# A change to a kernel

A Trainium2 kernel in raw Bass. Each change is traced through the code before it is run; then its result is given, and at the end why.

## The inputs

The reference program's inputs, by name, type and shape:

~~~text
L0_attn_x: float32 [8, 512, 128]
L0_attn_time_maa_x: float32 [1, 1, 128]
L0_attn_time_maa: float32 [4, 1, 1, 128]
L0_attn_time_maa_w1: float32 [128, 128]
L0_attn_time_maa_w2: float32 [4, 128, 32]
L0_attn_time_decay: float32 [1, 1, 128]
L0_attn_time_decay_w1: float32 [64, 128]
L0_attn_time_decay_w2: float32 [128, 64]
L0_attn_time_aaaaa: float32 [1, 1, 128]
L0_attn_time_aaa_w1: float32 [16, 128]
L0_attn_time_aaa_w2: float32 [128, 16]
L0_attn_time_kkk_w1: float32 [16, 128]
L0_attn_time_kkk_w2: float32 [128, 16]
L0_attn_gate_w1: float32 [128, 128]
L0_attn_gate_w2: float32 [128, 128]
L0_attn_time_misc_a: float32 [1, 1, 128]
L0_attn_ma_w1: float32 [16, 128]
L0_attn_ma_w2: float32 [128, 16]
L0_attn_time_misc_k: float32 [1, 1, 128]
L0_attn_mk_w1: float32 [16, 128]
L0_attn_mk_w2: float32 [128, 16]
L0_attn_receptance: float32 [128, 128]
L0_attn_key_w: float32 [128, 128]
L0_attn_value: float32 [128, 128]
L0_attn_output: float32 [128, 128]
L0_attn_ln_w: float32 [128]
L0_attn_ln_b: float32 [128]
L0_attn_time_faaaa: float32 [128]
L0_ffn_Wr: float32 [48, 128]
L0_ffn_W1: float32 [48, 4, 128, 128]
L0_ffn_b1: float32 [48, 4, 128]
L0_ffn_W2: float32 [48, 4, 128, 32]
L0_ffn_b2: float32 [48, 4, 32]
L1_attn_Wq: float32 [256, 128]
L1_attn_Wk: float32 [256, 128]
L1_attn_Wv: float32 [128, 128]
L1_attn_Wo: float32 [128, 128]
L1_ffn_Wg: float32 [128, 8]
L1_ffn_W1: float32 [8, 128, 512]
L1_ffn_b1: float32 [8, 512]
L1_ffn_W2: float32 [8, 512, 128]
L1_ffn_b2: float32 [8, 128]
L2_attn_qkv_w: float32 [128, 384]
L2_attn_qkv_b: float32 [384]
L2_attn_out_w: float32 [128, 128]
L2_attn_out_b: float32 [128]
L2_attn_g_attn: float32 [128]
L2_attn_b_attn: float32 [128]
L2_attn_g1: float32 [128]
L2_attn_b1: float32 [128]
L2_attn_g2: float32 [128]
L2_attn_b2: float32 [128]
L2_attn_w_ctx: float32 [128, 128]
L2_attn_w_x: float32 [128, 128]
L2_attn_b_inl: float32 [128]
L2_attn_ff_w1: float32 [128, 512]
L2_attn_ff_b1: float32 [512]
L2_attn_ff_w2: float32 [512, 128]
L2_attn_ff_b2: float32 [128]
L2_ffn_w1_w: float32 [512, 128]
L2_ffn_w1_s: float32 [512]
L2_ffn_w2_w: float32 [512, 128]
L2_ffn_w2_s: float32 [512]
L2_ffn_h1_w: float32 [512, 512]
L2_ffn_h1_s: float32 [512]
L2_ffn_h2_w: float32 [512, 512]
L2_ffn_h2_s: float32 [512]
L2_ffn_w3_w: float32 [128, 512]
L2_ffn_w3_s: float32 [128]
L3_attn_W_in: float32 [128, 812]
L3_attn_W_out: float32 [256, 128]
L3_attn_dt_bias: float32 [4]
L3_attn_B_bias: float32 [4, 128]
L3_attn_C_bias: float32 [4, 128]
L3_attn_B_norm_w: float32 [128]
L3_attn_C_norm_w: float32 [128]
L3_attn_D: float32 [4]
L3_ffn_Wq: float32 [128, 128]
L3_ffn_Wk: float32 [128, 128]
L3_ffn_Wv: float32 [128, 128]
L3_ffn_Wo: float32 [128, 128]
L3_ffn_Wff: float32 [128, 128]
~~~

## The kernel

This version passes the check below. Parts that the changes do not touch are left out, as marked.

~~~python
from contextlib import ExitStack
import numpy as np
import concourse.bass as bass
from concourse import mybir
F32 = mybir.dt.float32
BF16 = mybir.dt.bfloat16
U32 = mybir.dt.uint32
I32 = mybir.dt.int32
ALU = mybir.AluOpType
ACT = mybir.ActivationFunctionType
AX = mybir.AxisListType
B, T, C = 8, 512, 128
# ... lines 13 to 16 left out
LANES = 2
def sems(nc, ctx, tag, names, lanes=1):
    made = {n: [nc.alloc_semaphore(f"{tag}_{n}{a}") for a in range(lanes)] for n in names.split()}
    ctx.callback(clear, nc, [s for lane in made.values() for s in lane])
    return made if lanes > 1 else {n: s[0] for n, s in made.items()}
# ... lines 22 to 24 left out
def norm_phase(nc, K, layer, src="X", dst="XN", gain=None, shift=None):
    X, XN, cst = K[src], K[dst], K["cst"]
    L = 4
    with ExitStack() as ctx:
        S = sems(nc, ctx, f"n{layer}", "mean cent sq var std rstd gained xn", L)
        ps = ctx.enter_context(nc.psum_tensor(f"n{layer}_ps", [128, 2 * L, T], F32))
# ... lines 31 to 57 left out
                    if gain is None:
                        v.tensor_tensor(XN[:, bass.ds((n + a) * T, T)], xc[:, a, :], sq[:, a, :],
                                        ALU.mult).then_inc(S["xn"][a], 1)
                        continue
                    v.scalar_tensor_tensor(out=xc[:, a, :], in0=xc[:, a, :], scalar=gain, in1=sq[:, a, :],
                                           op0=ALU.mult, op1=ALU.mult).then_inc(S["gained"][a], 1)
                    v.wait_ge(S["gained"][a], i + 1)
                    v.tensor_scalar(XN[:, bass.ds((n + a) * T, T)], xc[:, a, :], shift, None,
                                    ALU.add).then_inc(S["xn"][a], 1)
        @block.scalar
        def _(act):
            with act.Fori(0, B // L) as i:
                n = i * L
                for a in range(L):
                    act.wait_ge(S["cent"][a], i + 1)
                    act.wait_ge(S["xn"][a], i)
                    act.activation(sq[:, a, :], xc[:, a, :], ACT.Square).then_inc(S["sq"][a], 1)
                for a in range(L):
                    act.wait_ge(S["var"][a], i + 1)
                    act.activation(sq[:, a, :], ps[:, L + a, :], ACT.Ln,
                                   bias=cst("eps")).then_inc(S["std"][a], 1)
                for a in range(L):
                    act.wait_ge(S["std"][a], i + 1)
                    act.activation(sq[:, a, :], sq[:, a, :], ACT.Exp, scale=-0.5).then_inc(S["rstd"][a], 1)
M = T // 2
PAIRQ = 16
KK, PP, BB, KV, RR, VV, BON, GG, YV = 0, 2, 3, 5, 7, 9, 11, 13, 15
# ... lines 85 to 114 stand in the diff
                    v.wait_ge(S["xf"][a], i)
                    v.tensor_tensor(xp[:, a, M:T], x[:, 0], x[:, 1], ALU.subtract)
                    v.tensor_tensor(xp[:, a, 1:M], x[:, 1, 0:M - 1], x[:, 0, 1:M], ALU.subtract)
                    v.tensor_scalar(xp[:, a, 0:1], XN[:, bass.ds((i * LANES + a) * T, 1)], -1.0, None,
                                    ALU.mult).then_inc(S["diff"][a], 1)
                    v.wait_ge(S["diff"][a], i + 1)
# ... lines 121 to 237 stand in the diff
                    last.then_inc(S["delta"][a], 1)
                for a in range(LANES):
                    pe.wait_ge(S["xf"][a], i + 1)
                    pe.matmul(ps[:, a, 0, :], W("receptance"), xf[:, a, 0, :], start=True, stop=True)
                    pe.matmul(ps[:, a, 1, :], W("gate_w1"), xf[:, a, 0, :], start=True, stop=True)
                    pe.matmul(ps[0:64, a, 2, :], W("kkk_mk_w1"), xf[:, a, 2, :], start=True, stop=True)
                    pe.matmul(ps[:, a, 3, :], W("decay_aaa_ma_w1"), xf[:, a, 1, :],
# ... lines 245 to 263 stand in the diff
                    pe.wait_ge(S["a"][a], i + 1)
# ... lines 265 to 326 stand in the diff
    cst, Xt, Acc, IDX, WGT = K["cst"], K["Xt"], K["Acc"], K["IDX"], K["WGT"]
    w1d, w2d, b1d, b2d = K["A"]["e_w1"], K["A"]["e_w2"], K["A"]["e_b1"], K["A"]["e_b2"]
    Qd, Yd = K["Qd"], K["Yd"]
    H, N = 16, 8
    Qh = Qd.rearrange("q b (h n) t -> q (b h) n t", n=N)
    CP = 32
    IT = M // CP // LANES
    USED = VV + 2
    EL = E // IT
    EG = 3
    with ExitStack() as ctx:
        S = sems(nc, ctx, "rs", "loaded steps stored", LANES)
        zeroed = sems(nc, ctx, "rs", "zeroed")["zeroed"]
        chain = sems(nc, ctx, "rsc", "chain")["chain"]
        land = ctx.enter_context(nc.sbuf_tensor("rs_land", [128, LANES, USED, N, CP], F32))
        st = ctx.enter_context(nc.sbuf_tensor("rs_st", [128, 2, N, N], F32))
        sa = ctx.enter_context(nc.sbuf_tensor("rs_sa", [128, 2, N], F32))
        parts = ctx.enter_context(nc.sbuf_tensor("rs_parts", [128, 7, N, N], F32))
        yp = ctx.enter_context(nc.sbuf_tensor("rs_yp", [128, 2, N, N], F32))
        y = ctx.enter_context(nc.sbuf_tensor("rs_y", [128, LANES, N, 2, CP], F32))
        X = sems(nc, ctx, "ex", "w xg idx fetched tps xgt hps h yps y added", EL)
        biases = sems(nc, ctx, "exb", "biases")["biases"]
        tps = ctx.enter_context(nc.psum_tensor("ex_tps", [128, 2, T], F32))
        hps = ctx.enter_context(nc.psum_tensor("ex_hps", [128, EG, S4, CAP], F32))
        yps = ctx.enter_context(nc.psum_tensor("ex_yps", [128, 2, 512], F32))
        w1 = ctx.enter_context(nc.sbuf_tensor("ex_w1", [128, EL, S4, 128], F32))
        w2 = ctx.enter_context(nc.sbuf_tensor("ex_w2", [128, EL, S4, 32], F32))
        b1 = ctx.enter_context(nc.sbuf_tensor("ex_b1", [128, E * S4], F32))
# ... lines 355 to 365 left out
        def _(sp):
            sp.dma_start(b1[:], b1d).then_inc(biases, 16)
            with sp.Fori(0, IT) as i:
                for a in range(LANES):
# ... lines 370 to 372 left out
                    for group in groups(a):
                        for e in group:
                            sp.wait_ge(X["yps"][e], i)
                            sp.dma_start(w1[:, e], w1d[i * EL + e].rearrange("s d m -> d s m")).then_inc(X["w"][e], 16)
# ... lines 377 to 411 left out
        def _(pe):
            with pe.Fori(0, IT) as i:
                for group in groups(0) + groups(1):
                    for e in group:
# ... lines 416 to 427 left out
                        for s in range(S4):
                            last = pe.matmul(hps[:, e % EG, s, :], w1[:, e, s, :], xgt[:, e, :], start=True, stop=True)
# ... lines 430 to 444 left out
        def _(v):
            def wide(q, m, a):
# ... lines 447 to 453 left out
            with v.Fori(0, IT) as i:
                for a in range(LANES):
                    v.wait_ge(S["loaded"][a], 16 * USED * (i + 1))
                    v.wait_ge(S["stored"][a], 16 * i)
                    def outputs(m, before):
                        if before:
                            v.wait_ge(chain, before)
                        return v.tensor_tensor(yp[:], both(st[:, m % 2]), wide(RR, m, a), ALU.mult)
                    def sums(m):
                        return v.tensor_reduce(y[:, a, :, :, m].rearrange("p v e -> p e v"), yp[:], AX.X, ALU.add)
                    ORDER = "kkm decay sa vk outer ym sum ysum".split()
# ... lines 465 to 467 left out
                    for m in range(CP):
# ... lines 469 to 471 left out
                        v.tensor_tensor(parts[:, 0:2], both(now), wide(KK, m, a), ALU.mult).then_inc(chain, 1)
                        v.tensor_tensor(parts[:, 2], now, land[:, a, PP, :, m].unsqueeze(1).to_broadcast([128, N, N]),
# ... lines 474 to 476 left out
                        v.tensor_tensor(parts[:, 5:7], tall(land[:, a, VV:VV + 2, :, m]), wide(KV, m, a),
                                        ALU.mult).then_inc(chain, 1)
                        v.wait_ge(chain, done(m, "sa"))
                        v.tensor_tensor(parts[:, 3:5], tall(sa[:]), wide(BB, m, a), ALU.mult).then_inc(chain, 1)
# ... lines 481 to 494 left out
        def _(act):
            act.wait_ge(biases, 16)
            with act.Fori(0, IT) as i:
                for n, group in enumerate(groups(0) + groups(1)):
                    for e in group:
                        act.wait_ge(X["tps"][e], i + 1)
                        act.wait_ge(X["hps"][e], i)
                        act.activation(xgt[:, e, :], tps[:, e % 2, 0:CAP], ACT.Copy).then_inc(X["xgt"][e], 1)
                    for e in group:
# ... lines 504 to 508 left out
                        for s in range(S4):
                            last = act.activation(h[:, e % EG, s, :], hps[:, e % EG, s, :], ACT.Gelu,
                                                  bias=b1[:, bass.ds((i * EL + e) * S4 + s, 1)])
                        last.then_inc(X["h"][e], 1)
                    for e in group:
                        act.wait_ge(X["yps"][e], i + 1)
                        act.wait_ge(X["added"][e], 16 * i)
                        act.activation(ye[:, e, :], yps[:, e % 2, 0:C], ACT.Copy,
                                       scale=WGT[:, bass.ds(i * EL + e, 1)]).then_inc(X["y"][e], 1)
                    if n % 2:
                        a = n // 2
                        act.wait_ge(S["steps"][a], i + 1)
                        act.dma_start(Yd[:, :, :, bass.ds((i * LANES + a) * CP, CP)], y[:, a]).then_inc(S["stored"][a], 16)
            for a in range(LANES):
                act.wait_ge(S["stored"][a], 16 * IT)
def rwkv_out_phase(nc, K):
    SX, cst, W, Qd, Yd = K["SX"], K["cst"], K["w0"], K["Qd"], K["Yd"]
    Yv = Yd.rearrange("(b h) v e m -> b (h v) e m", b=B)
    L = 4
    IT = B // L
    with ExitStack() as ctx:
        S = sems(nc, ctx, "ro", "loaded whole mean cent sq var std rstd yn ynb yb o sps s", L)
        ps = ctx.enter_context(nc.psum_tensor("ro_ps", [128, L, 2, T], F32))
        y = ctx.enter_context(nc.sbuf_tensor("ro_y", [128, L, 3, T], F32))
        yv = ctx.enter_context(nc.sbuf_tensor("ro_yv", [128, L, M], F32))
# ... lines 534 to 536 left out
        def _(sp):
            with sp.Fori(0, IT) as i:
                for a in range(L):
                    sp.wait_ge(S["sps"][a], i)
                    sp.dma_start(y[:, a, 0, 1:M], Yv[i * L + a, :, 0, 0:M - 1]).then_inc(S["loaded"][a], 16)
                    sp.dma_start(y[:, a, 0, M:T], Yv[i * L + a, :, 1]).then_inc(S["loaded"][a], 16)
                    sp.dma_start(y[:, a, 1:3, :].rearrange("p q (e m) -> p (q e) m", e=2),
                                 Qd[BON:BON + 4, i * L + a].rearrange("q c t -> c q t")).then_inc(S["loaded"][a], 16)
                    sp.dma_start(yv[:, a, :], Qd[YV, i * L + a]).then_inc(S["loaded"][a], 16)
        @block.tensor
        def _(pe):
            with pe.Fori(0, IT) as i:
                for a in range(L):
                    pe.wait_ge(S["whole"][a], i + 1)
# ... lines 551 to 563 left out
        def _(act):
            with act.Fori(0, IT) as i:
                for a in range(L):
                    act.wait_ge(S["cent"][a], i + 1)
                    act.wait_ge(S["yn"][a], i)
                    act.activation(sq[:, a, :], y[:, a, 0, :], ACT.Square).then_inc(S["sq"][a], 1)
                for a in range(L):
                    act.wait_ge(S["var"][a], i + 1)
                    act.activation(sq[:, a, :], ps[:, a, 1, :], ACT.Ln, bias=cst("gn_eps")).then_inc(S["std"][a], 1)
                for a in range(L):
                    act.wait_ge(S["std"][a], i + 1)
                    act.activation(sq[:, a, :], sq[:, a, :], ACT.Exp, scale=-0.5).then_inc(S["rstd"][a], 1)
                for a in range(L):
                    act.wait_ge(S["sps"][a], i + 1)
                    act.activation(SX[:, bass.ds((i * L + a) * T, T)].rearrange("p (m e) -> p e m", e=2),
                                   ps[:, a, 0, :].rearrange("p (e m) -> p e m", e=2), ACT.Copy).then_inc(S["s"][a], 1)
        @block.vector
        def _(v):
            with v.Fori(0, IT) as i:
                for a in range(L):
                    v.wait_ge(S["loaded"][a], 64 * (i + 1))
                    v.tensor_copy(y[:, a, 0, 0:1], yv[:, a, 0:1])
                    v.tensor_tensor(y[:, a, 0, 1:M], y[:, a, 0, 1:M], yv[:, a, 1:M], ALU.add).then_inc(S["whole"][a], 1)
                for a in range(L):
                    v.wait_ge(S["mean"][a], i + 1)
                    v.wait_ge(S["whole"][a], i + 1)
# ... lines 590 to 599 left out
def route_phase(nc, K):
    XN, cst, W, Xt, Acc, LOG = K["XN"], K["cst"], K["w0"], K["Xt"], K["Acc"], K["LOG"]
    IT = B // 2
    Xv = Xt.rearrange("(b j p) c -> b p j c", p=128, j=NB)
    with ExitStack() as ctx:
        S = sems(nc, ctx, "rt", "xs logps logit tps tok stored", 2)
        P = sems(nc, ctx, "rtp", "zero zeroed blank")
# ... lines 607 to 626 left out
        def _(act):
            act.wait_ge(P["blank"], 1)
            with act.Fori(0, IT) as i:
                for a in range(2):
                    act.wait_ge(S["tps"][a], i)
                    act.activation(xs[:, a, :], XN[:, bass.ds((a * IT + i) * T, T)],
                                   ACT.Copy).then_inc(S["xs"][a], 1)
                for a in range(2):
                    act.wait_ge(S["logps"][a], i + 1)
                    act.activation(LOG[half(a), bass.ds(i * T, T)], lps[half(a), a, :],
                                   ACT.Copy).then_inc(S["logit"][a], 1)
        @block.vector
        def _(v):
            v.memset(LOG[32:64], 0.0).then_inc(P["blank"], 1)
            v.memset(zero[:], 0.0).then_inc(P["zero"], 1)
            with v.Fori(0, IT) as i:
                for a in range(2):
                    v.wait_ge(S["tps"][a], i + 1)
                    v.wait_ge(S["stored"][a], 16 * i)
                    v.tensor_copy(tok[:, a], tps[:, a]).then_inc(S["tok"][a], 1)
        @block.sync
        def _(sp):
            sp.wait_ge(P["zero"], 1)
            sp.dma_start(Acc.rearrange("(p r) c -> p (r c)", p=128), zero[:]).then_inc(P["zeroed"], 16)
            with sp.Fori(0, IT) as i:
                for a in range(2):
                    sp.wait_ge(S["tok"][a], i + 1)
                    sp.dma_start(Xv[a * IT + i], tok[:, a]).then_inc(S["stored"][a], 16)
            sp.wait_ge(P["zeroed"], 16)
            for a in range(2):
                sp.wait_ge(S["stored"][a], 16 * IT)
def best_eight(v, K, P, r):
    LOG, best, at, top, where = K["LOG"], K["BEST"], K["AT"], K["TOP"], K["WHERE"]
    eight = bass.ds(r * 8, 8)
    v.wait_ge(P["taken"], r)
    v.wait_ge(P["kept"], r)
    v.nop(nofuse=True)
    v.max(top[:], LOG[:]).then_inc(P["best"], 1)
    v.wait_ge(P["best"], r + 1)
    v.nop(nofuse=True)
    v.max_index(where[:], top[:], LOG[:]).then_inc(P["at"], 1)
    v.wait_ge(P["at"], r + 1)
    v.nop(nofuse=True)
    v.match_replace(LOG[:], top[:], LOG[:], -3.0e38).then_inc(P["taken"], 1)
    v.tensor_copy(best[:, eight], top[:])
    v.tensor_copy(at[:, eight], where[:]).then_inc(P["kept"], 1)
def choice_phase(nc, K):
    cst, IDX, WGT, best, at = K["cst"], K["IDX"], K["WGT"], K["BEST"], K["AT"]
    H = K["LOG"].shape[0]
    half = lambda a: slice(64 * a, 64 * a + E)
    with ExitStack() as ctx:
        P = sems(nc, ctx, "ch", "atf turned side flipped at2 val first diff gated rows neg e rsum w cols idx")
# ... lines 679 to 685 left out
        first = ctx.enter_context(nc.sbuf_tensor("ch_first", [128, E], F32))
        second = ctx.enter_context(nc.sbuf_tensor("ch_second", [128, E], F32))
        diff = ctx.enter_context(nc.sbuf_tensor("ch_diff", [128, E], F32))
# ... lines 689 to 705 left out
        def _(act):
            act.wait_ge(P["neg"], 1)
            act.activation(w[:], rps[:], ACT.Exp, bias=small[:, 0:1], accum_out=small[:, 1:2]).then_inc(P["e"], 1)
        @block.vector
        def _(v):
# ... lines 711 to 714 left out
            v.tensor_tensor(first[:], t[:, 0, half(0)], fps[:, 0, :], ALU.is_ge).then_inc(P["first"], 1)
# ... lines 716 to 718 left out
            v.tensor_tensor(diff[:], t[:, 1, half(0)], second[:], ALU.subtract).then_inc(P["diff"], 1)
            v.wait_ge(P["first"], 1)
# ... lines 721 to 732 left out
def collect_phase(nc, K):
    GX, cst, Acc = K["GX"], K["cst"], K["Acc"]
    Av = Acc.rearrange("(b j p) c -> b p j c", p=128, j=NB)
    with ExitStack() as ctx:
        S = sems(nc, ctx, "co", "loaded tps g", LANES)
# ... lines 738 to 763 left out
def choose_phase(nc, K):
    XN, cst, W, Sd, Gd = K["XN"], K["cst"], K["w1"], K["Sd"], K["Gd"]
    IT = B // LANES
    PER = 128 // E1
    with ExitStack() as ctx:
        S = sems(nc, ctx, "ch", "logps score", LANES)
        P = sems(nc, ctx, "chp", "out back thr0 cand count total keep thr gt need eqn off rank ok sel gate stored")
# ... lines 771 to 773 left out
        sc = ctx.enter_context(nc.sbuf_tensor("ch_sc", [128, NT // PER], F32))
# ... lines 775 to 848 left out
def ffn1_phase(nc, K):
    XN, GX, W, Gd = K["XN"], K["GX"], K["w1"], K["Gd"]
    F = 4
    with ExitStack() as ctx:
        S = sems(nc, ctx, "f1", "gates used x")
        H = sems(nc, ctx, "f1h", "ps act yps t", E1)
        w1 = ctx.enter_context(nc.sbuf_tensor("f1_w1s", [128, E1, F * 128], F32))
        w2 = ctx.enter_context(nc.sbuf_tensor("f1_w2s", [128, E1, F, C], F32))
# ... lines 857 to 861 left out
        HB = [sems(nc, ctx, f"f1b{f}", "ps act", E1) for f in range(F)]
# ... lines 863 to 899 left out
        def _(act):
            with act.Fori(0, B) as i:
                for e in range(E1):
# ... lines 903 to 906 left out
                    for f in range(F):
                        act.wait_ge(HB[f]["ps"][e], i + 1)
                        act.activation(h[:, e % 2, f, :], hps[:, f, :], ACT.Gelu,
                                       bias=W("ffb1")[:, e * F + f:e * F + f + 1]).then_inc(HB[f]["act"][e], 1)
# ... lines 911 to 926 left out
def inertia_phase(nc, K):
    XN, SX, cst, W = K["XN"], K["SX"], K["cst"], K["w2"]
    ITERS, F = 8, 4
    L = 4
    IT = B // L
    with ExitStack() as ctx:
        S = sems(nc, ctx, "in", "x2 v0 mean cent sq var std rstd gained n "
                 "x3 mean2 cent2 sq2 var2 std2 rstd2 gained2 n2 out", L)
        small = sems(nc, ctx, "inw", "w")["w"]
        R = sems(nc, ctx, "inr", "pre u t v xs", L)
        HF = sems(nc, ctx, "inf", "ps h used", L)
        ps = ctx.enter_context(nc.psum_tensor("in_ps", [128, L, 2, T], F32))
        sb = lambda name, *n: ctx.enter_context(nc.sbuf_tensor("in_" + name, [128, L, *n, T], F32))
# ... lines 940 to 989 left out
        def _(act):
            with act.Fori(0, IT) as i:
# ... lines 992 to 1014 left out
                for f in range(F):
                    for a in range(L):
# ... lines 1017 to 1021 left out
                        act.activation(h[:, a, f % 2, :], ps[:, a, 0, :], ACT.Gelu,
                                       bias=W("ff_b1")[:, f:f + 1]).then_inc(HF["h"][a], 1)
# ... lines 1024 to 1072 left out
def split_phase(nc, K, tag, src, wq, wk, wv, tiles, dim, bias=None, qscale=1.0):
# ... lines 1074 to 1077 left out
    with ExitStack() as ctx:
        S = sems(nc, ctx, tag, "xs vps v ones")
        U = [sems(nc, ctx, f"{tag}{a}", "ps f hi r1 mid lo stored", N) for a in range(1)][0]
        ps = ctx.enter_context(nc.psum_tensor(tag + "_ps", [128, N, T], F32))
        vps = ctx.enter_context(nc.psum_tensor(tag + "_vps", [128, NB, C], F32))
# ... lines 1083 to 1100 left out
        def _(act):
            with act.Fori(0, B) as i:
                for n in range(N):
                    act.wait_ge(U["ps"][n], i + 1)
                    act.wait_ge(U["r1"][n], i)
                    act.activation(f[:, n, :], ps[:, n, :], ACT.Identity, scale=qscale if n < tiles else 1.0,
                                   bias=0.0 if bias is None else bias[:, n:n + 1]).then_inc(U["f"][n], 1)
# ... lines 1108 to 1149 left out
GROUPS, GH = 4, 4
def open_bank(pe, K, bank):
    pe.matmul(bank, K["zero"][:, 0:128], K["zero"][:], start=True, stop=False, skip_group_check=True)
def causal_phase(nc, K, tag, dst, D, softmax):
    VA, Pd, cst, out = K["VA"], K["Pd"], K["cst"], K[dst]
# ... lines 1155 to 1160 left out
    with ExitStack() as ctx:
        S = sems(nc, ctx, tag, "ready count half vc sums vsum den rec num y")
        G = sems(nc, ctx, tag + "g", "blank loaded out va av placed", GROUPS)
        HD = sems(nc, ctx, tag + "h", "score power kept3 kept1", H)
        ps = ctx.enter_context(nc.psum_tensor(tag + "_ps", [128, 2, 3 * T], F32))
        O = ctx.enter_context(nc.psum_tensor(tag + "_o", [128, 2, T], F32))
        qs = ctx.enter_context(nc.sbuf_tensor(tag + "_qs", [128, GROUPS, GH, T], BF16))
# ... lines 1168 to 1257 left out
        def _(act):
            with act.Fori(0, B) as i:
                for h in range(H):
# ... lines 1261 to 1266 left out
                    act.activation(pw[:, h % BUF, 0:SPAN], ps[:, h % 2, 0:SPAN],
                                   ACT.Exp if softmax else ACT.Square, scale=SC[0],
                                   bias=0.0 if softmax else cst("rhalf")).then_inc(HD["power"][h], 1)
# ... lines 1270 to 1365 left out
def maxima_and_mlp_phase(nc, K):
    XN, GX, W = K["XN"], K["GX"], K["w2f"]
    F = 4
    STEPS = F + 4 * F + 2
    Pd, Md, cst = K["Pd"], K["Md"], K["cst"]
    H, D = GROUPS * GH, 8
    R = len(TERMS) * D
    LOADS = 16 * 2 * len(TERMS)
    with ExitStack() as ctx:
        S = sems(nc, ctx, "mx", "tps hi mid stored")
        G = sems(nc, ctx, "mxg", "loaded", GROUPS)["loaded"]
        U = sems(nc, ctx, "mxu", "far top", 3)
        M = sems(nc, ctx, "gm", "ops out")
        L = [sems(nc, ctx, f"gm{n}", "ps sb", F) for n in range(4)]
        ps = ctx.enter_context(nc.psum_tensor("mx_ps", [128, 3, T], F32))
# ... lines 1381 to 1386 left out
        qs = ctx.enter_context(nc.sbuf_tensor("mx_qs", [R, GROUPS, GH, T], BF16))
        ks = ctx.enter_context(nc.sbuf_tensor("mx_ks", [R, GROUPS, GH, T], BF16))
        mx = ctx.enter_context(nc.sbuf_tensor("mx_mx", [128, NB, H], F32))
# ... lines 1390 to 1481 left out
        def _(act):
            with act.Fori(0, B) as i:
                for f in range(F):
                    act.wait_ge(L[0]["ps"][f], i + 1)
                    act.wait_ge(L[3]["ps"][F - 1], i)
                    act.activation(h1[:, f, :], mps[:, 2 * f % F, :], ACT.Silu,
                                   scale=W("s1")[:, f:f + 1]).then_inc(L[0]["sb"][f], 1)
                for n, dst, sc in ((2, h1, "sh1"), (3, h2, "sh2")):
                    for f in range(F):
# ... lines 1491 to 1493 left out
                        act.activation(dst[:, f, :], mps[:, f, :], ACT.Gelu,
                                       scale=W(sc)[:, f:f + 1]).then_inc(L[n]["sb"][f], 1)
# ... lines 1496 to 1498 left out
def project_phase(nc, K, tag, name, w, bias=0.0):
    X = K[name]
    L = 4
    with ExitStack() as ctx:
        S = sems(nc, ctx, tag, "ps out", L)
        ps = ctx.enter_context(nc.psum_tensor(tag + "_ps", [128, L, T], F32))
# ... lines 1505 to 1513 left out
        def _(act):
            with act.Fori(0, B // L) as i:
                for a in range(L):
                    act.wait_ge(S["ps"][a], i + 1)
                    act.activation(X[:, bass.ds((i * L + a) * T, T)], ps[:, a, :], ACT.Identity,
                                   bias=bias).then_inc(S["out"][a], 1)
def column_attention_phase(nc, K):
    GX, VA, Pd, cst = K["GX"], K["VA"], K["Pd"], K["cst"]
    H, D = GROUPS * GH, 8
    R, M = 128, 32
# ... lines 1524 to 1526 left out
    with ExitStack() as ctx:
        G = sems(nc, ctx, "cag", "loaded out placed", GROUPS)
        U = sems(nc, ctx, "cau", "score top exp", NB)
        V = sems(nc, ctx, "cav", "value", BUF * NB)
        HD = sems(nc, ctx, "cah", "rz vz", H)
        S = sems(nc, ctx, "ca", "blank vs0")
        ps = ctx.enter_context(nc.psum_tensor("ca_ps", [128, NB, T], F32))
        O = ctx.enter_context(nc.psum_tensor("ca_o", [128, 2, T], F32))
        qs = ctx.enter_context(nc.sbuf_tensor("ca_qs", [R, 2, GH, T], BF16))
        ks = ctx.enter_context(nc.sbuf_tensor("ca_ks", [R, 2, GH, T], BF16))
        pw = ctx.enter_context(nc.sbuf_tensor("ca_pw", [128, BUF, NB, T], F32))
        mx = ctx.enter_context(nc.sbuf_tensor("ca_mx", [128, H, NB], F32))
# ... lines 1539 to 1605 left out
        def _(act):
            with act.Fori(0, B) as i:
                for h in range(H):
                    for jk in range(NB):
                        act.wait_ge(V["value"][h % BUF * NB + jk], i * (H // BUF) + h // BUF)
                        act.wait_ge(U["top"][jk], i * H + h + 1)
                        act.activation(pw[:, h % BUF, jk, :], ps[:, jk, :], ACT.Exp,
                                       bias=mx[:, h, jk:jk + 1], accum_out=z[:, h, jk:jk + 1]).then_inc(U["exp"][jk], 1)
# ... lines 1614 to 1647 left out
def l2_gelu_phase(nc, K):
    GX, cst, W = K["GX"], K["cst"], K["w3"]
    L = 4
    IT = B // L
    with ExitStack() as ctx:
        S = sems(nc, ctx, "lg", "z z1 sq ss std rs n w w1 sq2 ss2 std2 rs2 n2 out", L)
        ps = ctx.enter_context(nc.psum_tensor("lg_ps", [128, L, 2, T], F32))
# ... lines 1655 to 1678 left out
        def _(act):
            with act.Fori(0, IT) as i:
                for tag, src in (("", "z1"), ("2", "w1")):
# ... lines 1682 to 1684 left out
                    for a in range(L):
                        act.wait_ge(S["ss" + tag][a], i + 1)
                        act.activation(sq[:, a, :], ps[:, a, 1, :], ACT.Ln,
                                       bias=cst("tiny")).then_inc(S["std" + tag][a], 1)
# ... lines 1689 to 1706 left out
def ssm_rows_phase(nc, K):
    XN, cst, W, Rd, COL = K["XN"], K["cst"], K["w3a"], K["Rd"], K["COL"]
    HB = B * 4
    with ExitStack() as ctx:
        S = sems(nc, ctx, "sr", "ps z az ez lz sp a1 adt ell sub gam bd beta cps col stored sp2")
        ps = ctx.enter_context(nc.psum_tensor("sr_ps", [HB, 3, T], F32))
# ... lines 1713 to 1772 left out
def ssm_phase(nc, K):
    XN, SX, cst, W, Rd, COL = K["XN"], K["SX"], K["cst"], K["w3a"], K["Rd"], K["COL"]
# ... lines 1775 to 1778 left out
    with ExitStack() as ctx:
        S = sems(nc, ctx, "ss", "xs dx rows bcps ang angsb pj2 xt sq ms std rs norm at th n n1 c1 c2 clamp "
                 "sin abs cos cosm yz sps s z0 z0sb z1 z1sb")
        HD = sems(nc, ctx, "sh", "cps b0 t2 turned qk dd dec m1 m2 dm a y", H)
        ps = ctx.enter_context(nc.psum_tensor("ss_ps", [128, 8, T], F32))
        sb = lambda name, *n: ctx.enter_context(nc.sbuf_tensor("ss_" + name, [128, *n], F32))
# ... lines 1785 to 1789 left out
        mm, own = sb("mm", H, NB, 128), sb("own", NB, 128)
# ... lines 1791 to 2095 left out
    wide = lambda w: w.T.reshape(4, 128, -1).transpose(1, 0, 2).reshape(128, -1)
# ... lines 2097 to 2109 left out
    z, x, bb, cc, dt, aa, trap, ang = [w[:, o[n]:o[n + 1]] for n in range(8)]
# ... lines 2111 to 2183 left out
def update_phase(nc, K, layer, out=None):
    X, SX, GX = K["X"], K["SX"], K["GX"]
# ... lines 2186 to 2188 left out
        S = sems(nc, ctx, f"u{layer}", "gate prod added stored", 1)
# ... lines 2190 to 2227 left out
        K = {"A": A}
# ... lines 2229 to 2241 left out
        first = [weights(ctx, "cst"), (K["X"][:], A["x"])]
# ... lines 2243 to 2314 left out
    I = {n: _np.asarray(a) for n, a in inputs.items()}
# ... lines 2316 to 2334 left out
~~~

## The check

Each version is built for the chip and then run in the instruction-level simulator with its race detector on. The run must end, and the outputs must be finite and agree with the reference within bounds. A version can fail by a data race, a semaphore race, a deadlock, NaN or inf, wrong values, a read of memory that it has not written, or a refusal by the build. The simulator fills memory that was never written with NaN and refuses most reads of bytes that still belong to an earlier tile. The race detector takes semaphore waits and drains, with what follows from them, as order. Queue order serves between TensorE's matmuls and transposes, except in the row-tile case below; on another engine it does not order a compute instruction's write after an earlier compute instruction's read, whatever the distance. It also counts as data races, when nothing orders them, two engines on one PSUM bank and 32-partition quadrant, reads included; two matmuls from different row tiles of one tiling mode into one bank and quadrant; and two Pool instructions in which different Q7 cores both read or both write the same 16 partitions, the cores being counted from each operand's start partition. A wait on an engine's compute instruction covers its earlier compute instructions. Most reads of SBUF or PSUM bytes last written under another tensor's name are refused, padding included.

## Change 1, to the kernel above

~~~diff
--- before.py
+++ after.py
@@ -85,30 +85,45 @@
 def rwkv_pre_phase(nc, K):
     XN, cst, W, Qd = K["XN"], K["cst"], K["w0"], K["Qd"]
     with ExitStack() as ctx:
-        S = sems(nc, ctx, "rp", "dots mm wide pairw corr pairs bb diff xxx mixps mix delta xf lowps lowr low hips hev kksq z "
+        S = sems(nc, ctx, "rp", "dots mm wide pairw corr pairs bb kv diff xxx mixps mix delta xf lowps low hips hev kksq z "
                  "lateps a ma mk nrm az ez lz w ew wm km f1 f2 k2 kn rn kkn b vps v k3 rk bonps q stored", LANES)
         ps = ctx.enter_context(nc.psum_tensor("rp_ps", [128, LANES, 4, T], F32))
         sb = lambda name, n: ctx.enter_context(nc.sbuf_tensor("rp_" + name, [128, LANES, n, T], F32))
         xp = ctx.enter_context(nc.sbuf_tensor("rp_xp", [128, LANES, T], F32))
         xf = sb("xf", 4)
-        t = sb("t", 6)
-        ew = sb("ew", 1)
-        q = ctx.enter_context(nc.sbuf_tensor("rp_q", [128, LANES, PAIRQ, M], F32))
+        z = sb("z", 1)
+        ts = [sb(f"t{n}", 5) for n in range(2)]
+        ews = [sb(f"ew{n}", 1) for n in range(2)]
+        tile = ctx.enter_context(nc.sbuf_tensor("rp_q", [128, LANES, PAIRQ, M], F32))
+        lent = [K[n][:].rearrange("p (s m) -> p s m", m=M) for n in ("SX", "GX")]
+        qs = [[tile[:, 0], tile[:, 1]], lent]
         P = sems(nc, ctx, "rpp", "best at taken kept")
         block = ctx.enter_context(nc.Block())
         IT = B // LANES
         ROUNDS = CAP // 8 // IT
         def halves(i, a):
             return XN[:, bass.ds((i * LANES + a) * T, T)].rearrange("p (m e) -> p e m", e=2)
-        def whole(a, first):
-            return q[:, a, first:first + 2, :].rearrange("p e m -> p (e m)")
+        def buffers(i):
+            return ts[i % 2], ews[i % 2], qs[i % 2]
+        def whole(tile, first):
+            return tile[:, first:first + 2, :].rearrange("p e m -> p (e m)")
         def split(tile):
             return tile.rearrange("p (e m) -> p e m", e=2)
         def twice(half):
             return half.unsqueeze(1).to_broadcast([128, 2, M])
         @block.vector
         def _(v):
-            with v.Fori(0, IT) as i:
+            def correct(i):
+                t, ew, q = buffers(i)
+                for a in range(LANES):
+                    v.wait_ge(S["dots"][a], i + 1)
+                    v.wait_ge(S["bb"][a], i + 1)
+                    v.wait_ge(S["v"][a], i + 1)
+                    v.tensor_tensor(split(t[:, a, 2, :]), split(ps[:, a, 2, :]), twice(q[a][:, KK]), ALU.mult)
+                    v.tensor_tensor(t[:, a, 3, 0:M], ps[:, a, 3, 0:M], q[a][:, BB + 1], ALU.mult)
+                    v.tensor_tensor(q[a][:, YV], ps[:, a, 3, M:T], q[a][:, VV], ALU.mult).then_inc(S["corr"][a], 1)
+            for i in range(IT):
+                t, ew, q = buffers(i)
                 for a in range(LANES):
                     x = halves(i, a)
                     v.wait_ge(S["rk"][a], i)
@@ -121,117 +136,124 @@
                     v.wait_ge(S["mixps"][a], i)
                     v.wait_ge(S["ew"][a], i)
                     v.wait_ge(S["wm"][a], i)
-                    v.scalar_tensor_tensor(out=split(t[:, a, 0, :]), in0=split(xp[:, a, :]), scalar=W("maa_x"), in1=x,
+                    v.scalar_tensor_tensor(out=split(z[:, a, 0, :]), in0=split(xp[:, a, :]), scalar=W("maa_x"), in1=x,
                                            op0=ALU.mult, op1=ALU.add).then_inc(S["xxx"][a], 1)
                 best_eight(v, K, P, i * ROUNDS)
+                if i:
+                    correct(i - 1)
                 for a in range(LANES):
                     x = halves(i, a)
                     v.wait_ge(S["delta"][a], i + 1)
-                    v.wait_ge(S["pairs"][a], i)
+                    if i:
+                        v.wait_ge(S["pairs"][a], i - 1)
                     for f in range(4):
-                        last = v.scalar_tensor_tensor(out=t[:, a, 1 + f, :], in0=ps[:, a, f, :],
+                        last = v.scalar_tensor_tensor(out=t[:, a, f, :], in0=ps[:, a, f, :],
                                                       scalar=W("maa")[:, f:f + 1], in1=xp[:, a, :],
                                                       op0=ALU.add, op1=ALU.mult)
                     last.then_inc(S["f1"][a], 1)
                     v.wait_ge(S["f1"][a], 2 * i + 1)
                     for f in range(4):
-                        last = v.tensor_tensor(split(xf[:, a, f, :]), split(t[:, a, 1 + f, :]), x, ALU.add)
+                        last = v.tensor_tensor(split(xf[:, a, f, :]), split(t[:, a, f, :]), x, ALU.add)
                     last.then_inc(S["xf"][a], 1)
-                for a in range(LANES):
-                    v.wait_ge(S["lowps"][a], i + 1)
-                    v.wait_ge(S["stored"][a], 16 * i)
-                    v.tensor_copy(whole(a, RR), ps[:, a, 0, :]).then_inc(S["lowr"][a], 1)
                 best_eight(v, K, P, i * ROUNDS + 1)
                 for a in range(LANES):
                     v.wait_ge(S["hips"][a], i + 1)
-                    v.tensor_copy(whole(a, GG), ps[:, a, 0, :])
-                    v.tensor_copy(whole(a, KV), ps[:, a, 1, :])
-                    v.tensor_scalar(t[:, a, 0, :], ps[:, a, 3, :], W("decay"), None,
+                    if i:
+                        v.wait_ge(S["stored"][a], 16 * (i - 1))
+                    v.tensor_scalar(z[:, a, 0, :], ps[:, a, 3, :], W("decay"), None,
                                     ALU.add).then_inc(S["z"][a], 1)
-                    v.tensor_copy(whole(a, KK), ps[:, a, 2, :]).then_inc(S["hev"][a], 1)
+                    v.tensor_copy(whole(q[a], KK), ps[:, a, 2, :]).then_inc(S["hev"][a], 1)
                 best_eight(v, K, P, i * ROUNDS + 2)
+                best_eight(v, K, P, i * ROUNDS + 3)
                 for a in range(LANES):
                     v.wait_ge(S["lz"][a], i + 1)
-                    v.scalar_tensor_tensor(out=t[:, a, 0, :], in0=t[:, a, 0, :], scalar=0.0, in1=t[:, a, 1, :],
+                    v.scalar_tensor_tensor(out=z[:, a, 0, :], in0=z[:, a, 0, :], scalar=0.0, in1=t[:, a, 0, :],
                                            op0=ALU.min, op1=ALU.subtract).then_inc(S["w"][a], 1)
                     v.wait_ge(S["mk"][a], i + 1)
                     v.wait_ge(S["w"][a], i + 1)
-                    v.scalar_tensor_tensor(out=t[:, a, 2, :], in0=t[:, a, 0, :], scalar=-0.5, in1=t[:, a, 5, :],
+                    v.scalar_tensor_tensor(out=t[:, a, 1, :], in0=z[:, a, 0, :], scalar=-0.5, in1=t[:, a, 4, :],
                                            op0=ALU.add, op1=ALU.mult).then_inc(S["wm"][a], 1)
-                    v.scalar_tensor_tensor(out=t[:, a, 1, :], in0=t[:, a, 4, :], scalar=-1.0, in1=t[:, a, 3, :],
+                    v.scalar_tensor_tensor(out=t[:, a, 0, :], in0=t[:, a, 3, :], scalar=-1.0, in1=t[:, a, 2, :],
                                            op0=ALU.add, op1=ALU.mult).then_inc(S["f1"][a], 1)
                     v.wait_ge(S["f1"][a], 2 * i + 2)
-                    v.tensor_tensor(t[:, a, 1, :], t[:, a, 4, :], t[:, a, 1, :],
+                    v.tensor_tensor(t[:, a, 0, :], t[:, a, 3, :], t[:, a, 0, :],
                                     ALU.subtract).then_inc(S["f2"][a], 1)
                     v.wait_ge(S["f2"][a], i + 1)
-                    v.tensor_tensor(whole(a, KV), whole(a, KV), t[:, a, 1, :],
+                    v.wait_ge(S["kv"][a], i + 1)
+                    v.tensor_tensor(whole(q[a], KV), whole(q[a], KV), t[:, a, 0, :],
                                     ALU.mult).then_inc(S["k2"][a], 1)
                     v.wait_ge(S["km"][a], i + 1)
                     v.wait_ge(S["k2"][a], i + 1)
-                    v.tensor_tensor(whole(a, KV), whole(a, KV), t[:, a, 2, :],
+                    v.tensor_tensor(whole(q[a], KV), whole(q[a], KV), t[:, a, 1, :],
                                     ALU.mult).then_inc(S["k3"][a], 1)
                     v.wait_ge(S["rn"][a], i + 1)
-                    v.tensor_tensor(whole(a, KK), whole(a, KK), xf[:, a, 1, :],
+                    v.tensor_tensor(whole(q[a], KK), whole(q[a], KK), xf[:, a, 1, :],
                                     ALU.mult).then_inc(S["kkn"][a], 1)
                     v.wait_ge(S["kkn"][a], i + 1)
-                    v.scalar_tensor_tensor(out=whole(a, BB), in0=whole(a, KK), scalar=-1.0, in1=t[:, a, 3, :],
+                    v.scalar_tensor_tensor(out=whole(q[a], BB), in0=whole(q[a], KK), scalar=-1.0, in1=t[:, a, 2, :],
                                            op0=ALU.mult, op1=ALU.mult).then_inc(S["bb"][a], 1)
                     v.wait_ge(S["k3"][a], i + 1)
-                    v.scalar_tensor_tensor(out=t[:, a, 1, :], in0=whole(a, RR), scalar=W("faaaa"),
-                                           in1=whole(a, KV), op0=ALU.mult, op1=ALU.mult).then_inc(S["rk"][a], 1)
-                    v.wait_ge(S["vps"][a], i + 1)
-                    v.tensor_copy(whole(a, VV), ps[:, a, 0, :]).then_inc(S["v"][a], 1)
+                    v.scalar_tensor_tensor(out=t[:, a, 0, :], in0=whole(q[a], RR), scalar=W("faaaa"),
+                                           in1=whole(q[a], KV), op0=ALU.mult, op1=ALU.mult).then_inc(S["rk"][a], 1)
                     v.wait_ge(S["v"][a], i + 1)
                     v.wait_ge(S["bonps"][a], i + 1)
-                    v.tensor_tensor(whole(a, BON), ps[:, a, 1, :], whole(a, VV),
+                    v.tensor_tensor(whole(q[a], BON), ps[:, a, 1, :], whole(q[a], VV),
                                     ALU.mult).then_inc(S["q"][a], 1)
-                best_eight(v, K, P, i * ROUNDS + 3)
-                for a in range(LANES):
-                    v.wait_ge(S["dots"][a], i + 1)
-                    v.wait_ge(S["bb"][a], i + 1)
-                    v.tensor_tensor(split(t[:, a, 3, :]), split(ps[:, a, 2, :]), twice(q[:, a, KK]), ALU.mult)
-                    v.tensor_tensor(t[:, a, 4, 0:M], ps[:, a, 3, 0:M], q[:, a, BB + 1], ALU.mult)
-                    v.tensor_tensor(q[:, a, YV], ps[:, a, 3, M:T], q[:, a, VV], ALU.mult).then_inc(S["corr"][a], 1)
+            correct(IT - 1)
         @block.gpsimd
         def _(g):
-            with g.Fori(0, IT) as i:
-                for a in range(LANES):
-                    carried = q[:, a, KK + 1:RR + 1:RR - KK - 1, :]
+            for i in range(IT):
+                t, ew, q = buffers(i)
+                for a in range(LANES):
+                    carried = q[a][:, KK + 1:RR + 1:RR - KK - 1, :]
                     w0, w1 = ew[:, a, 0, 0:M], ew[:, a, 0, M:T]
                     g.wait_ge(S["kkn"][a], i + 1)
-                    g.wait_ge(S["lowr"][a], i + 1)
+                    g.wait_ge(S["low"][a], i + 1)
                     g.wait_ge(S["bb"][a], i + 1)
                     g.wait_ge(S["f2"][a], i + 1)
                     g.wait_ge(S["wm"][a], i + 1)
-                    g.wait_ge(S["corr"][a], i)
-                    g.tensor_tensor(split(t[:, a, 4, :]), twice(q[:, a, BB]), carried, ALU.mult)
+                    g.tensor_tensor(split(t[:, a, 3, :]), twice(q[a][:, BB]), carried, ALU.mult)
                     g.wait_ge(S["k3"][a], i + 1)
-                    g.tensor_tensor(split(t[:, a, 5, :]), twice(q[:, a, KV]), carried, ALU.mult).then_inc(S["mm"][a], 1)
+                    g.tensor_tensor(split(t[:, a, 4, :]), twice(q[a][:, KV]), carried, ALU.mult).then_inc(S["mm"][a], 1)
                     g.wait_ge(S["ew"][a], i + 1)
-                    g.tensor_tensor(split(t[:, a, 2, :]), twice(w0), carried, ALU.mult).then_inc(S["wide"][a], 1)
-                    g.tensor_tensor(q[:, a, PP], w0, w1, ALU.mult)
+                    g.tensor_tensor(split(t[:, a, 1, :]), twice(w0), carried, ALU.mult).then_inc(S["wide"][a], 1)
+                    g.tensor_tensor(q[a][:, PP], w0, w1, ALU.mult)
                     g.wait_ge(S["mm"][a], i + 1)
                     g.wait_ge(S["rk"][a], i + 1)
-                    g.tensor_tensor(q[:, a, BB], q[:, a, BB], w1, ALU.mult)
-                    g.tensor_tensor(q[:, a, KV], q[:, a, KV], w1, ALU.mult).then_inc(S["pairw"][a], 1)
+                    g.tensor_tensor(q[a][:, BB], q[a][:, BB], w1, ALU.mult)
+                    g.tensor_tensor(q[a][:, KV], q[a][:, KV], w1, ALU.mult).then_inc(S["pairw"][a], 1)
+                for a in range(LANES):
                     g.wait_ge(S["corr"][a], i + 1)
                     g.wait_ge(S["wide"][a], i + 1)
                     g.wait_ge(S["pairw"][a], i + 1)
                     g.wait_ge(S["rk"][a], i + 1)
-                    g.tensor_tensor(q[:, a, KK + 1], t[:, a, 2, 0:M], t[:, a, 3, 0:M], ALU.add)
-                    g.tensor_tensor(q[:, a, RR, 0:M - 1], t[:, a, 2, M + 1:T], t[:, a, 3, M + 1:T], ALU.add)
-                    g.tensor_tensor(q[:, a, KV], q[:, a, KV], t[:, a, 4, 0:M], ALU.add).then_inc(S["pairs"][a], 1)
+                    g.tensor_tensor(q[a][:, KK + 1], t[:, a, 1, 0:M], t[:, a, 2, 0:M], ALU.add)
+                    g.tensor_tensor(q[a][:, RR, 0:M - 1], t[:, a, 1, M + 1:T], t[:, a, 2, M + 1:T], ALU.add)
+                    g.tensor_tensor(q[a][:, KV], q[a][:, KV], t[:, a, 3, 0:M], ALU.add).then_inc(S["pairs"][a], 1)
         @block.tensor
         def _(pe):
-            with pe.Fori(0, IT) as i:
+            def dots(i):
+                t, ew, q = buffers(i)
+                for a in range(LANES):
+                    pe.wait_ge(S["mm"][a], i + 1)
+                    pe.wait_ge(S["nrm"][a], i + 1)
+                    pe.wait_ge(S["mk"][a], i + 1)
+                    for n in range(2):
+                        last = pe.matmul(ps[:, a, 2 + n, :], cst("headsum"), t[:, a, 3 + n, :], start=True, stop=True)
+                    last.then_inc(S["dots"][a], 1)
+            for i in range(IT):
+                t, ew, q = buffers(i)
                 for a in range(LANES):
                     pe.wait_ge(S["xxx"][a], i + 1)
                     pe.wait_ge(S["q"][a], i)
+                    pe.wait_ge(S["v"][a], i)
+                    pe.matmul(ps[:, a, 0, :], W("maa_w1"), z[:, a, 0, :],
+                              start=True, stop=True).then_inc(S["mixps"][a], 1)
+                if i:
+                    dots(i - 1)
+                for a in range(LANES):
+                    pe.wait_ge(S["mix"][a], i + 1)
                     pe.wait_ge(S["corr"][a], i)
-                    pe.matmul(ps[:, a, 0, :], W("maa_w1"), t[:, a, 0, :],
-                              start=True, stop=True).then_inc(S["mixps"][a], 1)
-                for a in range(LANES):
-                    pe.wait_ge(S["mix"][a], i + 1)
                     for f in range(4):
                         r = slice(32 * f, 32 * f + 32)
                         last = pe.matmul(ps[:, a, f, :], W("maa_w2")[r, :], xf[r, a, 0, :], start=True, stop=True)
@@ -245,19 +267,19 @@
                               start=True, stop=True).then_inc(S["lowps"][a], 1)
                 for a in range(LANES):
                     pe.wait_ge(S["low"][a], i + 1)
-                    pe.wait_ge(S["lowr"][a], i + 1)
-                    pe.matmul(ps[:, a, 0, :], W("gate_w2"), t[:, a, 1, :], start=True, stop=True)
+                    pe.matmul(ps[:, a, 0, :], W("gate_w2"), t[:, a, 0, :], start=True, stop=True)
                     pe.matmul(ps[:, a, 1, :], W("key_w"), xf[:, a, 2, :], start=True, stop=True)
                     pe.matmul(ps[:, a, 2, :], W("key_w"), xf[:, a, 2, :], start=True, stop=False)
-                    pe.matmul(ps[:, a, 2, :], W("kkk_w2"), t[0:32, a, 2, :], start=False, stop=True)
-                    pe.matmul(ps[:, a, 3, :], W("decay_w2"), t[0:64, a, 3, :],
+                    pe.matmul(ps[:, a, 2, :], W("kkk_w2"), t[0:32, a, 1, :], start=False, stop=True)
+                    pe.matmul(ps[:, a, 3, :], W("decay_w2"), t[0:64, a, 2, :],
                               start=True, stop=True).then_inc(S["hips"][a], 1)
                 for a in range(LANES):
                     pe.wait_ge(S["hev"][a], i + 1)
+                    pe.wait_ge(S["kv"][a], i + 1)
                     pe.wait_ge(S["kksq"][a], i + 1)
-                    pe.matmul(ps[:, a, 0, :], W("aaa_w2")[64:96, :], t[64:96, a, 3, :], start=True, stop=True)
-                    pe.matmul(ps[:, a, 1, :], W("ma_w2")[96:128, :], t[96:128, a, 3, :], start=True, stop=True)
-                    pe.matmul(ps[:, a, 3, :], W("mk_w2")[32:64, :], t[32:64, a, 2, :], start=True, stop=True)
+                    pe.matmul(ps[:, a, 0, :], W("aaa_w2")[64:96, :], t[64:96, a, 2, :], start=True, stop=True)
+                    pe.matmul(ps[:, a, 1, :], W("ma_w2")[96:128, :], t[96:128, a, 2, :], start=True, stop=True)
+                    pe.matmul(ps[:, a, 3, :], W("mk_w2")[32:64, :], t[32:64, a, 1, :], start=True, stop=True)
                     pe.matmul(ps[:, a, 2, :], cst("headsum"), xf[:, a, 0, :],
                               start=True, stop=True).then_inc(S["lateps"][a], 1)
                 for a in range(LANES):
@@ -265,62 +287,67 @@
                     pe.matmul(ps[:, a, 0, :], W("value"), xf[:, a, 3, :],
                               start=True, stop=True).then_inc(S["vps"][a], 1)
                     pe.wait_ge(S["rk"][a], i + 1)
-                    pe.matmul(ps[:, a, 1, :], cst("headsum"), t[:, a, 1, :],
+                    pe.matmul(ps[:, a, 1, :], cst("headsum"), t[:, a, 0, :],
                               start=True, stop=True).then_inc(S["bonps"][a], 1)
-                for a in range(LANES):
-                    pe.wait_ge(S["mm"][a], i + 1)
-                    pe.wait_ge(S["nrm"][a], i + 1)
-                    pe.wait_ge(S["mk"][a], i + 1)
-                    for n in range(2):
-                        last = pe.matmul(ps[:, a, 2 + n, :], cst("headsum"), t[:, a, 4 + n, :], start=True, stop=True)
-                    last.then_inc(S["dots"][a], 1)
+            dots(IT - 1)
         @block.scalar
         def _(act):
-            with act.Fori(0, IT) as i:
+            for i in range(IT):
+                t, ew, q = buffers(i)
                 for a in range(LANES):
                     act.wait_ge(S["mixps"][a], i + 1)
                     act.wait_ge(S["vps"][a], i)
                     act.activation(xf[:, a, 0, :], ps[:, a, 0, :], ACT.Tanh).then_inc(S["mix"][a], 1)
                 for a in range(LANES):
                     act.wait_ge(S["lowps"][a], i + 1)
-                    act.activation(t[:, a, 1, :], ps[:, a, 1, :], ACT.Tanh)
-                    act.activation(t[0:32, a, 2, :], ps[0:32, a, 2, :], ACT.Tanh)
-                    act.activation(t[32:64, a, 2, :], ps[32:64, a, 2, :], ACT.Copy)
-                    act.activation(t[0:64, a, 3, :], ps[0:64, a, 3, :], ACT.Tanh)
-                    act.activation(t[64:128, a, 3, :], ps[64:128, a, 3, :], ACT.Copy).then_inc(S["low"][a], 1)
-                for a in range(LANES):
+                    if i:
+                        act.wait_ge(S["stored"][a], 16 * (i - 1))
+                    act.activation(whole(q[a], RR), ps[:, a, 0, :], ACT.Copy)
+                    act.activation(t[:, a, 0, :], ps[:, a, 1, :], ACT.Tanh)
+                    act.activation(t[0:32, a, 1, :], ps[0:32, a, 2, :], ACT.Tanh)
+                    act.activation(t[32:64, a, 1, :], ps[32:64, a, 2, :], ACT.Copy)
+                    act.activation(t[0:64, a, 2, :], ps[0:64, a, 3, :], ACT.Tanh)
+                    act.activation(t[64:128, a, 2, :], ps[64:128, a, 3, :], ACT.Copy).then_inc(S["low"][a], 1)
+                for a in range(LANES):
+                    act.wait_ge(S["hips"][a], i + 1)
+                    act.activation(whole(q[a], GG), ps[:, a, 0, :], ACT.Copy)
+                    act.activation(whole(q[a], KV), ps[:, a, 1, :], ACT.Copy).then_inc(S["kv"][a], 1)
                     act.wait_ge(S["hev"][a], i + 1)
-                    act.activation(xf[:, a, 0, :], whole(a, KK), ACT.Square).then_inc(S["kksq"][a], 1)
+                    act.activation(xf[:, a, 0, :], ps[:, a, 2, :], ACT.Square).then_inc(S["kksq"][a], 1)
                 for a in range(LANES):
                     act.wait_ge(S["lateps"][a], i + 1)
-                    act.activation(t[:, a, 3, :], ps[:, a, 0, :], ACT.Sigmoid, bias=W("aaaaa")).then_inc(S["a"][a], 1)
-                    act.activation(t[:, a, 4, :], ps[:, a, 1, :], ACT.Sigmoid, bias=W("misc_a"))
-                    act.activation(t[:, a, 5, :], ps[:, a, 3, :], ACT.Sigmoid, bias=W("misc_k")).then_inc(S["mk"][a], 1)
+                    act.activation(t[:, a, 2, :], ps[:, a, 0, :], ACT.Sigmoid, bias=W("aaaaa")).then_inc(S["a"][a], 1)
+                    act.activation(t[:, a, 3, :], ps[:, a, 1, :], ACT.Sigmoid, bias=W("misc_a"))
+                    act.activation(t[:, a, 4, :], ps[:, a, 3, :], ACT.Sigmoid, bias=W("misc_k")).then_inc(S["mk"][a], 1)
                 for a in range(LANES):
                     act.activation(xf[:, a, 1, :], ps[:, a, 2, :], ACT.Ln, bias=cst("tiny")).then_inc(S["nrm"][a], 1)
                 for a in range(LANES):
                     act.wait_ge(S["z"][a], i + 1)
-                    act.activation(t[:, a, 1, :], t[:, a, 0, :], ACT.Abs).then_inc(S["az"][a], 1)
+                    act.activation(t[:, a, 0, :], z[:, a, 0, :], ACT.Abs).then_inc(S["az"][a], 1)
                     act.wait_ge(S["az"][a], i + 1)
-                    act.activation(t[:, a, 1, :], t[:, a, 1, :], ACT.Exp, scale=-1.0).then_inc(S["ez"][a], 1)
+                    act.activation(t[:, a, 0, :], t[:, a, 0, :], ACT.Exp, scale=-1.0).then_inc(S["ez"][a], 1)
                     act.wait_ge(S["nrm"][a], i + 1)
                     act.activation(xf[:, a, 1, :], xf[:, a, 1, :], ACT.Exp, scale=-0.5).then_inc(S["rn"][a], 1)
                     act.wait_ge(S["ez"][a], i + 1)
-                    act.activation(t[:, a, 1, :], t[:, a, 1, :], ACT.Ln, bias=1.0).then_inc(S["lz"][a], 1)
+                    act.activation(t[:, a, 0, :], t[:, a, 0, :], ACT.Ln, bias=1.0).then_inc(S["lz"][a], 1)
                 for a in range(LANES):
                     act.wait_ge(S["w"][a], i + 1)
-                    act.wait_ge(S["pairs"][a], i)
-                    act.activation(ew[:, a, 0, :], t[:, a, 0, :], ACT.Exp, bias=cst("mhalf")).then_inc(S["ew"][a], 1)
+                    if i:
+                        act.wait_ge(S["pairs"][a], i - 1)
+                    act.activation(ew[:, a, 0, :], z[:, a, 0, :], ACT.Exp, bias=cst("mhalf")).then_inc(S["ew"][a], 1)
                     act.wait_ge(S["wm"][a], i + 1)
-                    act.activation(t[:, a, 2, :], t[:, a, 2, :], ACT.Exp).then_inc(S["km"][a], 1)
+                    act.activation(t[:, a, 1, :], t[:, a, 1, :], ACT.Exp).then_inc(S["km"][a], 1)
+                    act.wait_ge(S["vps"][a], i + 1)
+                    act.activation(whole(q[a], VV), ps[:, a, 0, :], ACT.Copy).then_inc(S["v"][a], 1)
         @block.sync
         def _(sp):
-            with sp.Fori(0, IT) as i:
+            for i in range(IT):
+                t, ew, q = buffers(i)
                 for a in range(LANES):
                     sp.wait_ge(S["q"][a], i + 1)
                     sp.wait_ge(S["corr"][a], i + 1)
                     sp.wait_ge(S["pairs"][a], i + 1)
-                    sp.dma_start(Qd[:, i * LANES + a].rearrange("q c t -> c q t"), q[:, a]).then_inc(S["stored"][a], 16)
+                    sp.dma_start(Qd[:, i * LANES + a].rearrange("q c t -> c q t"), q[a]).then_inc(S["stored"][a], 16)
             for a in range(LANES):
                 sp.wait_ge(S["stored"][a], 16 * IT)
 def scan_and_experts_phase(nc, K):
~~~

### Trace

1. Hunks in order.
 - Setup: `lowr` is dropped and `kv` added. `t` (6 slots) becomes `ts` (2 x 5 slots) plus a shared `z`. `ew` is doubled. `q` becomes `qs`: even trips use `rp_q`, odd trips use SX (lane 0) and GX (lane 1). `correct(i)` is a function.
 - Vector: the Fori is unrolled over IT = 8/2 = 4. `correct(i - 1)` runs inside trip i, with a last one after the loop. The RR, GG, KV and VV copies leave Vector. `pairs` and `stored` waits become `i - 1` and `16 * (i - 1)`.
 - Pool: two lane loops, with the `corr` part in the second. The `corr` wait at `i` is gone.
 - PE: `dots(i - 1)` follows the maa_w1 matmuls. Waits `v`, `kv` and a moved `corr` appear; the `lowr` wait goes.
 - Scalar: takes the RR, GG, KV and VV copies, squares `ps` bank 2 directly, and waits on `stored` and `pairs` one trip later.
 - Sync: the DMA source is `q[a]`, with no new wait.

2. Shapes and space. SX and GX are addressed with `bass.ds((i * L + a) * T, T)` over B tiles, which gives 8 x 512 = 4096 columns, equal to 16 slots x 256. The slice `KK + 1:RR + 1:RR - KK - 1` is 1:8:6, so slots 1 and 7 as before. Per partition the buffers were xp 4 + xf 16 + t 24 + ew 4 + q 32 = 80 KiB. They are now 4 + 16 + 4 + 40 + 8 + 32 = 104 KiB. The resident tensors are not printed, so no total can be formed. Declarations of SX and GX are left out too.

3. Are all 16 slots written before the store? KK, BB and BON by Vector; PP by Pool; RR, GG, KV and VV by Scalar; YV by `correct`. These are slots 0-15. Sync waits on `q`, `corr` and `pairs`. `q` follows Vector's wait on `v`, whose increment covers Scalar's earlier GG and KV copies; `pairs` covers Pool's PP. The DMA reads only written bytes, under the same names.

4. Deadlock by hand. In trip 0 Vector emits xxx=1, later bb=1 and q=1, with no `dots` wait. Pool's first loop yields mm=1 without `corr`. In trip 1 Vector emits xxx=2 before `correct(0)`. PE needs xxx=2, q=1 and v=1, issues maa_w1, then `dots(0)` with mm, nrm, mk at 1. Vector gets dots=1 and emits corr=1, and PE passes its `corr` wait before maa_w2. Trip 2 is the same with counts one higher. The final `dots(3)` and `correct(3)` need only trip 3's values of 4. Scalar's `v` for lane 0 comes before its lane 1 `w` wait, so Vector's lane 0 `bonps`/`v` waits are met. No cycle.

5. PSUM banks, 4 per lane.
 - Bank 0: gate_w2 overwrites after `low`, which covers Scalar's RR read. lateps waits on `kv`, covering GG. The next maa_w1 waits on `v`, covering VV.
 - Bank 1: lateps waits on `kv`; bonps follows `rk`, which depends on `mk` and so on the misc_a read. maa_w2 comes after the `q` wait.
 - Bank 2: Scalar's Square waits on `hev`, so Vector's KK copy is finished; lateps waits on `kksq`; `dots` waits on `nrm`.
 - Bank 3: Vector's decay read is covered by `hev`, Scalar's sigmoid by `mk`, and `correct`'s read by `corr` before maa_w2.
 No two engines are left unordered on one bank.

6. `t` reuse. Trip 2 reuses `ts[0]` after Vector's `pairs >= 1`, Pool's last act for trip 0. That increment comes after `corr`, which comes after `dots`, so the reads of slots 1-4 are over. Slot 0's bonps read is covered by Vector's own `bonps` wait. Trip 1 needs `pairs >= 0` and uses fresh `ts[1]`. `ew` is guarded by the same count on Scalar.

7. Within one trip: the `t` slot 1 write by `wide` comes after `k3`, whose operation waited on `km`. Slot 3 is overwritten by Pool after `f2`, and slot 4 after `wm`. `correct` overwrites slots 2 and 3 after `bb` and `dots`. Pool's second loop waits on `corr`, `wide`, `pairw` and `rk`; its KK+1 and RR writes are therefore after the reads of `carried` and after Vector's `bb` and `rk` reads. The removed Pool `corr` wait protected a single `t`; that role passes to the pair of buffers.

8. `z` is shared. Vector rewrites it after `mixps`, `ew` and `wm` at i; the Exp that produces `ew` is the last outside reader, and Abs precedes it on Scalar. The decay write follows `hips`, which is after PE's maa_w1 read. Ordered.

9. `q` reuse and `stored`. The increment is `sp.dma_start(..., q[a]).then_inc(S["stored"][a], 16)`, one semaphore per lane for all four trips. The waits are `act.wait_ge(S["stored"][a], 16 * (i - 1))` and the same on Vector. For i = 1 the value is 0. For i = 2 it is 16, meant to say that trip 0's DMA from `rp_q` has finished.
 Can trip 1's DMA already be running then? Sync issues it on q >= 2, corr >= 2, pairs >= 2. corr = 2 comes from `correct(1)` in Vector's trip 2, before f1, xf and lowps of that trip, hence before the Scalar wait can matter. After corr = 2, pairs = 2 needs Pool only. No line between requires stored >= 16: the trip 1 waits are for 0, and Sync itself waits on `stored` only after its loop.
 So DMA 0 and DMA 1 of one lane may be in flight together, both adding to one semaphore.

10. Does issue on one Sync queue close this? The Trainium skill's DMA page states that completion is not FIFO per issuing engine. It also says that when two DMAs in flight share a semaphore, a wait for the earlier one's count can pass on increments of the later. Counting: DMA 0 at 10 plus DMA 1 at 6 reads 16, and Scalar overwrites RR in `rp_q` while DMA 0 still reads it. Trip 3 waits for 32 with DMA 2 possibly in flight beside DMA 1, the same shape. In the previous code Vector's wait of `16 * i` before RR was rewritten kept one DMA per lane outstanding.

11. Remaining places. `best_eight` takes rounds 0-15 in order with integer r, so its counts agree. Pool operands are all SBUF from partition 0, with no PSUM. Scalar may read PSUM and write SBUF. The final `stored >= 64` needs all increments, so it is unambiguous.

12. Weighing. Banks, `t`, `z` and liveness are ordered by named waits. The one fault is the wait for 16 (then 32) on `stored`, which increments of different DMAs can meet. The buffer overwrite is its consequence, so the ambiguous wait is named first. The forecast is a semaphore race; the remaining doubt is whether the detector takes DMAs of one queue as ordered.

Verdict before the run: it fails with a semaphore race (chance of passing: 24 in 100).

### Result

The version failed with a semaphore race.

~~~text
SemaphoreRace: Activation (I-1709) waits for semaphore $190 rp_stored0 >= 16, which can be met by SP (I-1850) (incremented it to 16) and also by SP (I-1858) (incremented it to 32): on hardware the wait may pass after either.
~~~

## Trying a fix

Step 9 found this fault. Lane 0's `rp_stored0 >= 16` on Activation (I-1709), meant for trip 0's DMA (SP I-1850, to 16), can also be met by increments of SP I-1858 (to 32), trip 1's DMA. Sync, the issuer, must await every earlier store of the lane.

~~~diff
--- before.py
+++ after.py
@@ -348,4 +348,5 @@
                     sp.wait_ge(S["corr"][a], i + 1)
                     sp.wait_ge(S["pairs"][a], i + 1)
+                    sp.wait_ge(S["stored"][a], 16 * i)
                     sp.dma_start(Qd[:, i * LANES + a].rearrange("q c t -> c q t"), q[a]).then_inc(S["stored"][a], 16)
             for a in range(LANES):
~~~

DMA i of a lane is now issued only after the lane's first i DMAs have added their full 16 each. Its increments therefore follow those counted by every wait for 16 or 32, on Activation and Vector, in both lanes. The new wait depends only on stores already issued, so it adds no cycle, and it takes no space. The double buffers stay. What remains is a hidden fault, such as the left-out uses of SX and GX, or wrong values. Chance of passing: 87 in 100.

The patched version passed the check.

The run confirms that one added wait closes the race and that the check finds no second fault; the patched version was not run on a chip. The cause's "must await every earlier store" is too strong: one semaphore per buffer would also do. The wait adds more order than needed. It gives up the overlap of a lane's consecutive stores, and it can hold back Sync's later stores, the other lane's included.

## Why change 1 failed

The rule is in the message and in the Trainium skill's DMA page: shared increments from two DMAs in flight can fill a count before the earlier one has finished. In the earlier kernel the wait of `16 * i` before the RR copy held each lane to one outstanding store. A chip could overwrite RR in `rp_q` while trip 0's store still reads it (not run).

The trace in hindsight. The forecast was right, and step 9 decided it; step 10 added the split count. Recounted: IT = 4, 104 KiB after against 80 before, 8 x 512 = 16 x 256 = 4096 columns, slots 0-15 and the final count 64 all hold. The result settles the closing doubt: one Sync queue does not make these increments ordered for the detector. The patched version, which adds only a `stored` wait on Sync, bears out for the check the orders claimed for banks, `t`, `z` and deadlock. Step 2's `bass.ds` addressing is printed for SX but not for GX, so GX's 4096 columns were assumed there. That nothing else needs SX and GX during this phase rests on left-out lines; the passing run bears it out for the check only. The end of step 7 is false: the Pool wait for `corr` at `i` was already implied by Pool's own wait for the same count in the trip before, and it still is in the new code. Its removal took away no order, so no role passed to the pair of buffers.

To carry over. When double buffering relaxes a wait on a DMA semaphore by one trip, check whether two DMAs that increment it can now be in flight together; if they can, a count below their full sum identifies neither.
